# A change to a kernel

A Trainium2 kernel in raw Bass. Each change is traced through the code before it is run; then its result is given, and at the end why.

## The inputs

From the reference program:

~~~python
kernel_name = 'mk_adaln_attn_ffn_d1_seqx_r8_5ad9c4'
~~~

The reference program's inputs, by name, type and shape:

~~~text
x: float32 [128, 32, 256]
cond_2048: float32 [128, 256]
L0_cond_rms_weight: float32 [256]
L0_cond_Wk: float32 [256, 256]
L0_cond_Wo: float32 [256, 256]
L0_cond_ln_gamma: float32 [256]
L0_cond_ln_beta: float32 [256]
L0_attn_W_attn: float32 [256, 768]
L0_attn_b_attn: float32 [768]
L0_attn_W_proj: float32 [256, 256]
L0_attn_b_proj: float32 [256]
L0_cond2_W_ih: float32 [256, 768]
L0_cond2_W_hh: float32 [256, 768]
L0_cond2_b_ih: float32 [768]
L0_cond2_b_hh: float32 [768]
L0_ffn_weight: float32 [256, 256]
L0_ffn_scale_weight: float32 [256]
L0_ffn_bias: float32 [256]
~~~

## The kernel

This version passes the check below. Parts that the changes do not touch are left out, as marked.

~~~python
from contextlib import ExitStack
import numpy as np
import concourse.bass as bass
from concourse import mybir
ALU = mybir.AluOpType
ACT = mybir.ActivationFunctionType
AX_X = mybir.AxisListType.X
F32 = mybir.dt.float32
I32 = mybir.dt.int32
F32R = mybir.dt.float32r
B, S, E = 128, 32, 256
NH, HD = 32, 8
NBLK = 8
P = 128
C = E // P
TB = P // S
GT = 4
GB = GT * TB
# ... lines 19 to 28 stand in the diff
HT = TH * S
VW = NQ * HD
MASKED = -10000.0
EPS = 1e-6
SCALE = float(np.float32(1.0) / np.sqrt(np.float32(HD)))
QUADS = S // 4
# ... lines 35 to 41 stand in the diff
FILL_OFFSET = {("r", 0): 0, ("z", 0): 0, ("r", 1): 1, ("z", 1): 1, ("n", 0): 2, ("n", 1): 3}
V_GAMMA, V_BETA, V_BPROJ, V_FFNB, V_BIH, V_BHH, V_BQ, V_BK, V_BV = 0, 2, 4, 6, 8, 14, 20, 22, 24
# ... lines 44 to 46 left out
def shape_constants():
# ... lines 48 to 50 left out
    fill = np.tile(np.where(causal, 0.0, MASKED - (k - q) * slope), (TB, 1))
    keep = np.tile(causal.astype(np.float32), (TB, 1))
    key = np.tile(np.exp((np.arange(S) - (S - 1)) * slope), P // S)[:, None]
    member = np.zeros((P, MH), np.float32)
    share = np.zeros((P, GC), np.float32)
    for b in range(GB):
        for row in (b, LO_ROW + b):
# ... lines 58 to 69 stand in the diff
        def sb(name, shape, dt=F32):
            return ctx.enter_context(nc.sbuf_tensor(name, shape, dt))
        def sem(name):
            return ctx.enter_context(nc.semaphore(name))
        xf = sb("xf", [P, C, NG, S, GB])
        yT_r = [sb(f"yT_r{k}", [P, C, GC], F32R) for k in range(2)]
        mx = sb("mx", [P, 2, NH])
        rden = sb("rden", [P, NH])
        on = sb("on", [P, E])
# ... lines 79 to 107 left out
        w_ih = sb("w_ih", [P, C, 3 * E])
        w_hh = sb("w_hh", [P, C, 3 * E])
# ... lines 110 to 116 stand in the diff
        hT = sb("hT", [P, 2, C, B])
        w_qkv_r = [sb(f"w_qkv_r{k}", [P, C, 3 * E], F32R) for k in range(2)]
        with ExitStack() as first_group_only:
            w_qkv = first_group_only.enter_context(nc.sbuf_tensor("w_qkv", [P, C, 3 * E], F32))
            kw_ahead = first_group_only.enter_context(nc.sbuf_tensor("kw_ahead", [P, NG + 1, E], F32))
            blkT_odd = first_group_only.enter_context(nc.sbuf_tensor("blkT_odd", [P, C, GB, NBLK], F32))
# ... lines 123 to 135 stand in the diff
        rg = sb("rg", [P, C, B])
        zg = sb("zg", [P, C, B])
# ... lines 138 to 144 left out
        Q_COLS, K_COLS, V_COLS = (slice(m * E, (m + 1) * E) for m in range(3))
        ident = kst[:, K_ID:K_ID + P]
        keep = kst[:, K_KEEP:K_KEEP + S].bitcast(I32)
        key_factor = kst[:, K_KEY:K_KEY + 1]
# ... lines 149 to 154 stand in the diff
        ps_m = ctx.enter_context(nc.psum_tensor("ps_m", [P, 512], F32))
        ps_a = ctx.enter_context(nc.psum_tensor("ps_a", [P, 1024], F32))
        l_xf = [sem(f"l_xf{k}") for k in range(NG)]
# ... lines 158 to 164 left out
        zeroed = sem("zeroed")
# ... lines 166 to 171 left out
        kw_out = sem("kw_out")
# ... lines 173 to 192 left out
        z_done = sem("z_done")
# ... lines 194 to 210 left out
        q_mm = sem("q_mm")
        k_mm = sem("k_mm")
        v_mm = sem("v_mm")
# ... lines 214 to 227 stand in the diff
        o_norm = sem("o_norm")
        ot_mm = sem("ot_mm")
# ... lines 230 to 232 left out
        xo_out = sem("xo_out")
        w_ready = sem("w_ready")
# ... lines 235 to 255 left out
        stored = [[sem(f"stored{q}_{m}") for m in range(C)] for q in range(2)]
# ... lines 257 to 259 left out
        shift_ps = ps_s[:, 0:3 * C]
        bias_ps = ps_s[:, 3 * C:4 * C]
        warm_ps = ps_s[:, 512:768]
        def blkT(k):
            return (blkT_even, blkT_odd)[k % 2]
# ... lines 265 to 270 stand in the diff
            return kw_ahead[:, k + 1, :] if k else kw_first[:, 1, :]
        def keys_and_outs(k):
            return kw_ahead[:, k % 2:k + 2:k + 1 - k % 2, :] if k else kw_first[:, :, :]
        def x_group(g):
            return x_tok[bass.ds(g * GT, GT), :, :].rearrange("t p e -> p t e")
# ... lines 276 to 286 left out
        def halves(p):
            def view(a, h):
                return a[:, h * 512:(h + 1) * 512].rearrange("p (h k) -> p h k", k=S)
            return [(h, view(masked, h), view(sc[:, p, :], h), mx[:, p, h * NH // 2:(h + 1) * NH // 2])
                    for h in range(2)]
        @block.sync
        def _(sp):
            def load_x(k):
                sp.dma_start(xf[:, :, k, :, :].rearrange("p c t b -> p c (t b)"), x_feat[k]).then_inc(l_xf[k], DMA)
            load_x(0)
            sp.dma_start(w_kwo[:, :, :], wkwo).then_inc(l_kwo, DMA)
            sp.dma_start(row[:, :, :], rows).then_inc(l_small, DMA)
            sp.dma_start(vec[:, :], vecs).then_inc(l_small, DMA)
            sp.dma_start(kst[:, :], consts).then_inc(l_small, DMA)
            load_x(1)
            load_x(2)
            sp.dma_start(xg[:, :, :], x_group(0)).then_inc(l_xg, DMA)
            load_x(3)
            sp.dma_start(w_qkv[:, :, :], wqkv).then_inc(l_qkv, DMA)
            sp.dma_start(w_p[:, :, :], wp).then_inc(l_wp, DMA)
            for k in range(4, NG):
                load_x(k)
# ... lines 309 to 318 stand in the diff
            def load_v(k, half):
                for h in range(HG):
                    sp.dma_start(vbd[32 * h:32 * h + 32, h, half, :, :],
                                 v_dram[bass.ds(k, 1), half, h, :, :].rearrange("o (b s) n -> s (o b) n", b=TB)
# ... lines 323 to 336 stand in the diff
            def group_loads(g, norm_ahead):
# ... lines 338 to 348 stand in the diff
                sp.wait_ge(pv_mm, 4 * g + 2)
                load_v(g + 1, 0)
                sp.wait_ge(v_out, 2 * g + 4)
                save_v(g + 1, 1)
                sp.wait_ge(pv_mm, 4 * g + 4)
                sp.wait_ge(v_saved, 2 * DMA * g + 4 * DMA)
# ... lines 355 to 357 left out
            def store(f, m):
                sp.wait_ge(f_out, 4 * C * f + 4 * m + 4)
                sp.dma_start(out[f, :, m, :], ost[:, f % 2, m, :]).then_inc(stored[f % 2][m], DMA)
            def store_last(half):
                f = QUADS - 1
                cols = slice(2 * half * B, (2 * half + 2) * B)
                sp.wait_ge(f_out, 4 * C * f + 4 * half + 4)
                sp.dma_start(out[f, :, :, cols], ost[:, f % 2, :, cols]).then_inc(stored[f % 2][half], DMA)
# ... lines 366 to 370 left out
            for q in range(2):
                for m in range(C):
                    sp.wait_ge(stored[q][m], DMA * (QUADS // 2))
        @block.gpsimd
        def _(pool):
            nc.gpsimd.memset(oT[:, :, :], 0.0).then_inc(warm_zeros, 1)
            nc.gpsimd.memset(minus_half[:, :], -0.5).then_inc(pool_consts, 1)
# ... lines 378 to 384 stand in the diff
                pool.wait_ge(y_done, GT * k)
                nc.gpsimd.tensor_tensor(rstd[:, :], mv[:, :, 1], eps_t[:, :], ALU.add).then_inc(eps_added, 1)
                nc.gpsimd.tensor_tensor(centre[:, :], mv[:, :, 0], minus_one[:, :], ALU.mult).then_inc(mean_neg, 1)
# ... lines 388 to 391 left out
                nc.gpsimd.tensor_tensor(centre[:, :], centre[:, :], rstd[:, :], ALU.mult).then_inc(centre_done, 1)
# ... lines 393 to 397 left out
            def inverse_rms(j):
                cols = slice(CHAINS[j][0], CHAINS[j][-1] + 1)
# ... lines 400 to 416 left out
            def fill_ones():
# ... lines 418 to 420 left out
                nc.gpsimd.tensor_copy(ones[:, :, 0:HG], head_key.unsqueeze(1).to_broadcast([P, GT * TB * NQ, HG])
                                      ).then_inc(zeroed, 1)
# ... lines 423 to 431 left out
            fill_ones()
# ... lines 433 to 442 stand in the diff
                    xs = xf[:, c, bass.ds(g, 1), :, i * TB:(i + 1) * TB].rearrange("p o t b -> p (o b) t")
                    nc.gpsimd.tensor_tensor(xs, xo[:, c, :].rearrange("p (b t) -> p b t", b=TB), xs,
                                            ALU.add).then_inc(x1_out, 1)
            def rest_of_gru_weights(i):
# ... lines 447 to 449 left out
                nc.gpsimd.tensor_tensor(w_r[1], w, w_r[0], ALU.subtract).then_inc(w_lo, 1)
# ... lines 451 to 467 left out
        def _(act):
            def copy_out(dst, src):
                return nc.scalar.activation(dst, src, ACT.Copy)
            def cond_out(k):
# ... lines 472 to 474 left out
                copy_out(keys_and_outs(k), product_bank(k).rearrange("p (a e) -> p a e", a=2)).then_inc(kw_out, 1)
            def round_proj(k, bank, first=False):
# ... lines 477 to 481 left out
                copy_out(proj_r[0:MH, :], bank).then_inc(proj_hi, 1)
# ... lines 483 to 486 left out
            def normalise_tokens(k, tiles=range(GT)):
                act.wait_ge(std_done, k + 2 if k else tiles[0] // TH + 1)
                act.wait_ge(centre_done, k + 2 if k else tiles[0] // TH + 1)
                for i in tiles:
                    nc.scalar.activation(y[:, i, :], y[:, i, :], ACT.Identity, bias=centre[:, i:i + 1],
                                         scale=rstd[:, i:i + 1]).then_inc(y_done, 1)
# ... lines 493 to 529 stand in the diff
                    act.wait_ge(x1_out, C * n)
                for c in range(C):
                    nc.scalar.activation(xo[:, c, :], ps_m[:, E + c * P:E + (c + 1) * P], ACT.Identity,
                                         bias=b_out[:, c:c + 1], scale=1.0).then_inc(xo_out, 1)
            def attn_out(n):
                act.wait_ge(ot_mm, n + 1)
                copy_out(oT[:, :, :].rearrange("p c n -> p (c n)"), ps_m[:, 0:E]).then_inc(ot_out, 1)
            def round_weights(cols):
                for c in range(C):
                    nc.scalar.activation(w_qkv_r[0][:, c, cols], w_qkv[:, c, cols], ACT.Identity,
                                         scale=vec[:, V_GAMMA + c:V_GAMMA + c + 1]).then_inc(wqkv_hi, 1)
            act.wait_ge(warm_zeros, 1)
            copy_out(vbd[:, :, :, :, :].rearrange("p f h b n -> p (f h b) n"),
                     oT[:, 0, :].unsqueeze(1).to_broadcast([P, (HG + 1) * GH * TB, TH * VW])).then_inc(vbd_zero, 1)
            cond_out(0)
            act.wait_ge(l_small, 3 * DMA)
            copy_out(share_r[:, :], share).then_inc(share_ready, 1)
            copy_out(masked[:, :].rearrange("p (h k) -> p h k", k=S),
                     kst[:, K_FILL:K_FILL + S].unsqueeze(1).to_broadcast([P, NH, S])).then_inc(filled, 1)
# ... lines 549 to 562 left out
            act.wait_ge(b_qkv_done, 1)
# ... lines 564 to 572 stand in the diff
            normalise_tokens(1)
            cond_out(5)
            softmax_exp(0, 0)
            def tile_step(g, i):
                n = GT * g + i
                last_group = g + 1 == NG
                if i == 0 and not last_group:
                    round_y(g + 1, 0)
# ... lines 581 to 587 stand in the diff
                    cond_exp(2 + g // 2)
                if i == 0 and not last_group:
# ... lines 590 to 595 stand in the diff
                if i == 2 and not last_group:
                    v_half(g + 1, 0)
                    v_half(g + 1, 1)
                if i == 3 and g + 2 < NG:
# ... lines 600 to 606 left out
                if g == NG - 2 and i <= C:
                    if i == 0:
                        act.wait_ge(wqkv_lo, 3 * C)
                        act.wait_ge(proj_mm, NG)
                        act.wait_ge(w_ready, 2)
                    if i < C:
                        copy_out(w_ih_r[0][:, i, :], w_ih[:, i, :]).then_inc(w_hi, 1)
                    else:
                        copy_out(w_f_r[0][:, :, :], w_f[:, :, :]).then_inc(w_hi, 1)
# ... lines 616 to 620 left out
            def sigmoid(t, gate):
                dst, mm, done, b0 = {"r": (rg, g_r, s_r, 0), "z": (zg, g_z, s_z, 2)}[gate]
                act.wait_ge(mm, t + 1)
                for c in range(C):
                    nc.scalar.activation(dst[:, c, :], gate_part(gate, c, t), ACT.Sigmoid,
                                         bias=brz[:, b0 + c:b0 + c + 1]).then_inc(done, 1)
# ... lines 627 to 654 left out
        def _(dve):
# ... lines 656 to 662 left out
            def cond_sums(k):
                keys, col = block_keys(k), slice(k, k + 1)
# ... lines 665 to 669 left out
            def cond_mean(j):
                cols = slice(CHAINS[j][0], CHAINS[j][-1] + 1)
                dve.wait_ge(kw_red, 2 * CHAINS[j][-1] + 2)
                nc.vector.tensor_scalar(rinv[:, cols], ssq[:, cols], 1.0 / E, EPS, ALU.mult, ALU.add).then_inc(c_mean, 1)
            def cond_scores(j):
                cols = slice(CHAINS[j][0], CHAINS[j][-1] + 1)
# ... lines 676 to 681 left out
            def cond_shift(j):
                w, row_ps, cTv, top, _ = chain_rows(j)
# ... lines 684 to 688 left out
            def cond_normalise(j):
                w, _, cTv, _, total = chain_rows(j)
# ... lines 691 to 721 left out
            def add_proj(k, banks):
                for h in range(2):
                    add_proj_half(k, h, banks)
# ... lines 725 to 738 left out
            def centre_half(h):
                part = slice(h * TH, (h + 1) * TH)
                dve.wait_ge(std_done, h + 1)
                nc.vector.scalar_tensor_tensor(centre[:, part], mv[:, part, 0], -1.0, rstd[:, part],
                                               ALU.mult, ALU.mult).then_inc(centre_done, 1)
            def token_stats(k):
                for i in range(GT):
                    dve.wait_ge(z_done, 2 * k + i // 2 + 1)
# ... lines 747 to 754 left out
            def rest_of_weights(done, cols):
                for c in range(C):
                    dve.wait_ge(wqkv_hi, C * (done - 1) + c + 1)
                    nc.vector.scalar_tensor_tensor(
                        w_qkv_r[1][:, c, cols], w_qkv[:, c, cols], vec[:, V_GAMMA + c:V_GAMMA + c + 1],
                        w_qkv_r[0][:, c, cols], ALU.mult, ALU.subtract).then_inc(wqkv_lo, 1)
            def rest_of_y(k):
                for c in range(C):
                    dve.wait_ge(yt_hi, C * k + c + 1)
                    nc.vector.tensor_tensor(yT_r[1][:, c, :], ps_a[:, c * 512:(c + 1) * 512], yT_r[0][:, c, :],
                                            ALU.subtract).then_inc(yt_lo, 1)
            def all_biases():
                dve.wait_ge(beta_mm, 1)
# ... lines 768 to 778 stand in the diff
                                              ps_s[:, h * 512:(h + 1) * 512].rearrange("p (h k) -> p h k", k=S)
                                              ).then_inc(sc_out, 1)
            def softmax_max(n, p):
# ... lines 782 to 792 stand in the diff
                nc.vector.reciprocal(rden[:, :].rearrange("p (q s) -> p q s", s=HG),
                                     o5[:, :, HG, 0:HG]).then_inc(den_inv, 1)
                dve.wait_ge(den_inv, n + 1)
                nc.vector.tensor_tensor(
                    on[:, :].rearrange("p (s q d) -> p q s d", q=NQ, s=HG), o5[:, :, 0:HG, :],
                    rden[:, :].rearrange("p (q s) -> p q s", s=HG).unsqueeze(3).to_broadcast([P, NQ, HG, HD]),
                    ALU.mult).then_inc(o_norm, 1)
# ... lines 800 to 835 left out
            rest_of_weights(3, V_COLS)
# ... lines 837 to 850 stand in the diff
                                        ALU.mult).then_inc(w_ready, 1)
                nc.vector.tensor_tensor(brz[:, :], vec[:, V_BIH:V_BIH + 4], vec[:, V_BHH:V_BHH + 4],
                                        ALU.add).then_inc(w_ready, 1)
            def tile_step(g, i):
                n = GT * g + i
# ... lines 856 to 864 left out
                if n + 1 < NT:
                    softmax_mask(n + 1, (n + 1) % 2)
                if i == 0 and g + 1 < NG:
# ... lines 868 to 873 stand in the diff
                    keep_weights(2 + g // 2)
                if norm_ahead and i == 1:
                    select_blocks(g + 2)
                if norm_ahead and i == 2:
# ... lines 878 to 884 stand in the diff
                    mean_and_variance(g + 2)
                if n > 0 and n - 1 not in BY_POOL:
                    residual(n - 1, (n - 1) // GT, (n - 1) % GT)
# ... lines 888 to 896 left out
            def state(t):
# ... lines 898 to 901 left out
                for c in range(C):
                    dve.wait_ge(s_r, C * t + c + 1)
                    nc.vector.scalar_tensor_tensor(rg[:, c, :], ps_o[:, c * B:(c + 1) * B],
                                                   vec[:, V_BHH + 4 + c:V_BHH + 5 + c], rg[:, c, :],
                                                   ALU.add, ALU.mult).then_inc(rh_done, 1)
# ... lines 907 to 970 left out
        def _(pe):
            def block_product(k, c):
                bank = product_bank(k)
# ... lines 974 to 994 left out
            def spread_proj(k, banks):
                pe.wait_ge(proj_lo, k + 1)
                for i in range(GT):
                    last = nc.tensor.matmul(banks[:, i * E:(i + 1) * E], share_r[:, i * P:(i + 1) * P],
                                            proj_r[:, :], start=True, stop=True)
                    if i % 2:
                        last.then_inc(r_mm, 1)
            def transpose_y(k):
                pe.wait_ge(z_done, 2 * k + 2)
                if 2 <= k < NG - EARLY + 2:
                    pe.wait_ge(kw_out, k + EARLY - 1)
                for c in range(C):
                    for i in range(GT):
                        pe.wait_ge(y_done, GT * k + i + 1)
# ... lines 1009 to 1011 left out
            def transpose_first_y():
                pe.wait_ge(z_done, 2)
# ... lines 1014 to 1020 left out
            def first_keys():
                pe.wait_ge(yt_hi, C)
                for lo in range(2):
                    for m in range(C):
                        pe.wait_ge(yt_lo, C if lo else m + 1)
                        for a, b in (((0, 0), (1, 0)), ((0, 1),))[lo]:
                            for c in range(C):
                                last = nc.tensor.matmul(ps_a[:, m * GC:(m + 1) * GC],
                                                        w_qkv_r[a][:, c, E + m * P:E + (m + 1) * P], yT_r[b][:, c, :],
                                                        start=(a == b == c == 0), stop=(b == 1 and c == C - 1))
# ... lines 1031 to 1037 stand in the diff
                    for c in range(C):
                        last = nc.tensor.matmul(bank, w_qkv_r[a][:, c, first_col + m * P:first_col + (m + 1) * P],
                                                yT_r[b][:, c, :], start=(a == b == c == 0), stop=(b == 1 and c == C - 1))
                last.then_inc(done, 1)
            def project_v(k, h):
# ... lines 1043 to 1049 stand in the diff
            def norm_shift():
                for part in range(3):
# ... lines 1052 to 1057 left out
            def value_bias():
                pe.wait_ge(b_qkv_done, 1)
                for m in range(C):
                    for c in range(C):
                        last = nc.tensor.matmul(bias_ps[:, m:m + 1], w_p[:, c, m * P:(m + 1) * P],
                                                b_qkv[:, 2 * C + c:2 * C + c + 1], start=(c == 0), stop=(c == C - 1))
                last.then_inc(bv_mm, 1)
            def work_ahead(k, i, h):
                if i == 0:
                    pe.wait_ge(yt_hi, C * k + C)
# ... lines 1068 to 1105 stand in the diff
                for q in range(NQ):
# ... lines 1107 to 1120 stand in the diff
            def project_out(n):
                pe.wait_ge(ot_out, n + 1)
                for m in range(C):
                    for c in range(C):
                        last = nc.tensor.matmul(ps_m[:, E + m * P:E + (m + 1) * P], w_p[:, c, m * P:(m + 1) * P],
# ... lines 1126 to 1140 left out
            pe.wait_ge(kw_out, 1)
# ... lines 1142 to 1154 left out
            first_keys()
            cond_col(1)
# ... lines 1157 to 1173 stand in the diff
                for which in gates:
                    done = {"r": g_r, None: g_n, "z": g_z}[which]
                    col = {"r": 0, "z": E, None: 2 * E}[which]
# ... lines 1177 to 1183 left out
                    if not first:
                        last.then_inc(done, 1)
            def tile_step(g, i):
                n = GT * g + i
                last_group, norm_ahead = g + 1 == NG, g + 2 < NG
                if i == 0 and not last_group:
                    transpose_y(g + 1)
                if n + 1 < NT:
                    scores(n + 1, (n + 1) // GT, (n + 1) % GT)
                if n == 1:
                    pe.wait_ge(kw_out, EARLY)
# ... lines 1195 to 1203 stand in the diff
                    project_out(n - 1)
                if i == 0 and g in (0, 2):
                    cond_row(2 + g // 2)
                if i < 3 and not last_group:
# ... lines 1208 to 1217 stand in the diff
                probs_v(n, g, i)
                if n == NT - 1:
                    pe.wait_ge(l_gru, 4 * DMA)
                    pe.wait_ge(sc_out, 2 * NT)
# ... lines 1222 to 1227 left out
            def exact_product(dst, w_r, col, rhs_r, first=True):
                for c in range(C):
                    for a, b in ((0, 0), (0, 1), (1, 0)):
                        last = nc.tensor.matmul(dst, w_r[a][:, c, col:col + P], rhs_r[b][:, c, :],
                                                start=first, stop=(c == C - 1 and a == 1), skip_group_check=True)
                        first = False
# ... lines 1234 to 1256 left out
            def ffn(f, m):
# ... lines 1258 to 1260 left out
                exact_product(ps_m[:, :], w_f_r, m * P, [h[:, f % 2, :, :] for h in h_r]).then_inc(f_mm, 1)
            def ffn_last(half, bank):
                f = QUADS - 1
                cols = slice(2 * half * B, (2 * half + 2) * B)
                pe.wait_ge(h_lo, 4 * f + 2 * half + 2)
# ... lines 1266 to 1283 left out
                        ffn(f, 1)
                    from_input("n", 1, t + 1, (npre_done, C * t + 2))
# ... lines 1286 to 1292 stand in the diff
                from_input("n", m, 0, None).then_inc(n_filled, 1)
# ... lines 1294 to 1310 left out
def kernel(x, cond_2048, L0_cond_rms_weight, L0_cond_Wk, L0_cond_Wo, L0_cond_ln_gamma, L0_cond_ln_beta,
# ... lines 1312 to 1315 left out
    a = {k: np.asarray(v) for k, v in locals().items() if not k.startswith("b") or k.startswith("b_")}
    x, cond = a["x"], a["cond_2048"]
    wa, ba = a["L0_attn_W_attn"], a["L0_attn_b_attn"]
# ... lines 1319 to 1325 stand in the diff
        return v.reshape(-1, P).T
    vecs = np.concatenate([feature(a[n]) for n in (
        "L0_cond_ln_gamma", "L0_cond_ln_beta", "L0_attn_b_proj", "L0_ffn_bias", "L0_cond2_b_ih", "L0_cond2_b_hh")]
        + [feature(qk_cols(ba[0:E])[0]), feature(qk_cols(ba[E:2 * E])[0]), feature(v_cols(ba[2 * E:])[0])], 1)
    rows = np.stack([cond[1], a["L0_cond_rms_weight"], a["L0_ffn_scale_weight"]])
# ... lines 1331 to 1357 left out
~~~

## The check

Each version is built for the chip and then run in the instruction-level simulator with its race detector on. The run must end, and the outputs must be finite and agree with the reference within bounds. A version can fail by a data race, a semaphore race, a deadlock, NaN or inf, wrong values, a read of memory that it has not written, or a refusal by the build. The simulator fills memory that was never written with NaN and refuses most reads of bytes that still belong to an earlier tile.

## Change 1, to the kernel above

~~~diff
--- before.py
+++ after.py
@@ -19,10 +19,8 @@
 NG = B // GB
 NT = B // TB
 HG = 4
-RH = 2
-KH = P // RH // 8
 NQ = NH // HG
-HW = NQ // 2
+RQ = NQ // C
 GC = GT * P
 GH = 2
 TH = GT // GH
@@ -35,7 +33,7 @@
 CHAINS = ((0,), (1,), (2, 3, 4), (5, 6, 7))
 CW = max(len(c) for c in CHAINS)
 EARLY = 6
-BY_POOL = range(NT - GT, NT - 1)
+BY_POOL = range(NT - 1)
 DMA = 16
 LO_ROW = 32
 MH = LO_ROW + GB
@@ -58,12 +56,14 @@
             member[b * NBLK:(b + 1) * NBLK, row] = 1.0
             share[row, b * S:(b + 1) * S] = 1.0
     head_key = np.where(np.arange(P)[:, None] // S == np.arange(HG), key, 0.0)
-    return np.ascontiguousarray(np.concatenate([np.eye(P), fill, keep, key, member, share, head_key], 1
+    head_row = np.where(np.arange(P)[:, None] % HG == np.arange(HG), SCALE, 0.0)
+    return np.ascontiguousarray(np.concatenate([np.eye(P), fill, keep, key, member, share, head_key, head_row], 1
                                                ).astype(np.float32))
 K_ID, K_FILL, K_KEEP, K_KEY, K_MEMBER = 0, P, P + S, P + 2 * S, P + 2 * S + 1
 K_SHARE = K_MEMBER + MH
 K_HEAD_KEY = K_SHARE + GC
-NCONST = K_HEAD_KEY + HG
+K_HEAD_ROW = K_HEAD_KEY + HG
+NCONST = K_HEAD_ROW + HG
 def adaln_attn_gru_ffn(nc, x_tok, x_feat, cond_t, wkwo, wqkv, wp, wih, whh, wf, vecs, rows, consts, v_dram, out):
     ctx = ExitStack()
     with ctx:
@@ -110,7 +110,7 @@
         vec = sb("vec", [P, NVEC])
         brz = sb("brz", [P, 4])
         row = sb("row", [P, NROW, E])
-        bq = sb("bq", [P, C])
+        bq = sb("bq", [P, C, HG])
         b_qkv = sb("b_qkv", [P, 3 * C])
         b_out = sb("b_out", [P, C])
         kst = sb("kst", [P, NCONST])
@@ -123,13 +123,12 @@
         w_ih_r = [sb(f"w_ih_r{k}", [P, C, 3 * E], F32R) for k in range(2)]
         w_f_r = [sb(f"w_f_r{k}", [P, C, E], F32R) for k in range(2)]
         with ExitStack() as attention_only:
-            kbd = attention_only.enter_context(nc.sbuf_tensor("kbd", [P, C, KH, GC], F32))
+            qz = attention_only.enter_context(nc.sbuf_tensor("qz", [P, 2, C, GB, HG, S], F32))
             vbd = attention_only.enter_context(nc.sbuf_tensor("vbd", [P, HG + 1, GH, TB, TH * VW], F32))
-            qn = attention_only.enter_context(nc.sbuf_tensor("qn", [P, 2, C, GC], F32))
-            kn = attention_only.enter_context(nc.sbuf_tensor("kn", [P, C, GC], F32))
+            kn = attention_only.enter_context(nc.sbuf_tensor("kn", [P, 2, C, GC], F32))
             vn = attention_only.enter_context(nc.sbuf_tensor("vn", [P, GH, HG, TH * VW], F32))
             sc = attention_only.enter_context(nc.sbuf_tensor("sc", [P, 2, NH * S], F32))
-            pT = attention_only.enter_context(nc.sbuf_tensor("pT", [P, NQ, P], F32))
+            pT = attention_only.enter_context(nc.sbuf_tensor("pT", [P, NH * S], F32))
             xg = attention_only.enter_context(nc.sbuf_tensor("xg", [P, GT, E], F32))
             y = attention_only.enter_context(nc.sbuf_tensor("y", [P, GT, E], F32))
             masked = attention_only.enter_context(nc.sbuf_tensor("masked", [P, NH * S], F32))
@@ -149,6 +148,7 @@
         member = kst[:, K_MEMBER:K_MEMBER + MH]
         share = kst[:, K_SHARE:K_SHARE + GC]
         head_key = kst[:, K_HEAD_KEY:K_HEAD_KEY + HG]
+        head_row = kst[:, K_HEAD_ROW:K_HEAD_ROW + HG]
         ps_s = ctx.enter_context(nc.psum_tensor("ps_s", [P, 1024], F32))
         ps_t = ctx.enter_context(nc.psum_tensor("ps_t", [P, 1024], F32))
         ps_o = ctx.enter_context(nc.psum_tensor("ps_o", [P, 512], F32))
@@ -214,14 +214,12 @@
         q_out = sem("q_out")
         k_out = sem("k_out")
         v_out = sem("v_out")
-        k_in = [sem("k_in0"), sem("k_in1")]
         v_in = [sem("v_in0"), sem("v_in1")]
         sc_mm = sem("sc_mm")
         sc_out = sem("sc_out")
         sc_max = sem("sc_max")
-        sc_sub = [sem("sc_sub_dve"), sem("sc_sub_pool")]
+        sc_sub = sem("sc_sub")
         sc_exp = sem("sc_exp")
-        pt_mm = sem("pt_mm")
         pt_out = sem("pt_out")
         pv_mm = sem("pv_mm")
         den_inv = sem("den_inv")
@@ -265,6 +263,8 @@
         def product_bank(k):
             return {0: ps_a[:, 0:512], 1: ps_m[:, :], 2: ps_t[:, 0:512], 3: ps_t[:, 512:1024],
                     4: ps_s[:, 512:1024], 5: ps_m[:, :]}.get(k, ps_a[:, 0:512])
+        def value_bank(k, h):
+            return (ps_m[:, :], ps_a[:, 0:512])[h] if k == 0 else ps_t[:, h * 512:(h + 1) * 512]
         def block_keys(k):
             return kw_ahead[:, k % 2, :] if k else kw_first[:, 0, :]
         def block_outs(k):
@@ -309,10 +309,6 @@
             for dst, src in ((w_ih, wih), (w_hh, whh), (w_f, wf)):
                 sp.dma_start(dst[:, :, :], src).then_inc(l_gru, DMA)
             sp.dma_start(hT[:, 1, :, :], cond_t).then_inc(l_gru, DMA)
-            def load_k(k, half):
-                cols = slice(half * TH * P, (half + 1) * TH * P)
-                for h in range(KH):
-                    sp.dma_start(kbd[h:P:KH, :, h, cols], kn[h:P:KH, :, cols]).then_inc(k_in[half], DMA)
             def save_v(k, half):
                 sp.dma_start(v_dram[bass.ds(k, 1), half, :, :, :].rearrange("o h p n -> p (o h) n"),
                              vn[:, half, :, :]).then_inc(v_saved, DMA)
@@ -323,14 +319,11 @@
                                  ).then_inc(v_in[half], DMA)
             sp.wait_ge(z_done, 2)
             sp.dma_start(xg[:, :, :], x_group(1)).then_inc(l_xg, DMA)
+            sp.wait_ge(v_out, 1)
+            save_v(0, 0)
+            sp.wait_ge(v_out, 2)
+            save_v(0, 1)
             sp.wait_ge(zeroed, 1)
-            sp.wait_ge(k_out, C)
-            load_k(0, 0)
-            load_k(0, 1)
-            sp.wait_ge(v_out, 2)
-            save_v(0, 0)
-            save_v(0, 1)
-            sp.wait_ge(zeroed, 2)
             sp.wait_ge(v_saved, 2 * DMA)
             load_v(0, 0)
             load_v(0, 1)
@@ -338,11 +331,6 @@
                 if norm_ahead:
                     sp.wait_ge(z_done, 2 * g + 4)
                     sp.dma_start(xg[:, :, :], x_group(g + 2)).then_inc(l_xg, DMA)
-                sp.wait_ge(k_out, 2 * g + 4)
-                sp.wait_ge(sc_mm, 8 * g + 4)
-                load_k(g + 1, 0)
-                sp.wait_ge(sc_mm, 8 * g + 8)
-                load_k(g + 1, 1)
                 sp.wait_ge(v_out, 2 * g + 3)
                 save_v(g + 1, 0)
                 sp.wait_ge(v_saved, 2 * DMA * g + 3 * DMA)
@@ -378,7 +366,6 @@
             nc.gpsimd.memset(minus_one[:, :], -1.0).then_inc(pool_consts, 1)
             nc.gpsimd.memset(eps_t[:, :], EPS).then_inc(pool_consts, 1)
             nc.gpsimd.memset(proj_r[:, :].bitcast(F32), 0.0).then_inc(proj_zero, 1)
-            nc.gpsimd.memset(kbd[:, :, :, :], 0.0).then_inc(zeroed, 1)
             pool.wait_ge(pool_consts, 3)
             def inverse_std(k):
                 pool.wait_ge(bn_done, 2 * k + 4)
@@ -433,10 +420,10 @@
             inverse_rms(2)
             inverse_std(1)
             def softmax_shift(n):
-                _, kept, shifted, m = halves(n % 2)[1]
-                pool.wait_ge(sc_max, 2 * n + 2)
-                nc.gpsimd.tensor_tensor(shifted, kept, m.unsqueeze(2).to_broadcast([P, NH // 2, S]),
-                                        ALU.subtract).then_inc(sc_sub[1], 1)
+                for h, kept, shifted, m in halves(n % 2):
+                    pool.wait_ge(sc_max, 2 * n + h + 1)
+                    nc.gpsimd.tensor_tensor(shifted, kept, m.unsqueeze(2).to_broadcast([P, NH // 2, S]),
+                                            ALU.subtract).then_inc(sc_sub, 1)
             def residual(n, g, i):
                 for c in range(C):
                     pool.wait_ge(xo_out, C * (n - BY_POOL[0]) + c + 1)
@@ -493,37 +480,34 @@
             def round_y(k, c):
                 act.wait_ge(yt_mm, C * k + c + 1)
                 copy_out(yT_r[0][:, c, :], ps_a[:, c * 512:(c + 1) * 512]).then_inc(yt_hi, 1)
+            def q_part(k, m, hg):
+                act.wait_ge(q_mm, C * k + m + 1)
+                if m == hg == 0 and k >= 2:
+                    act.wait_ge(sc_mm, 2 * GT * (k - 1))
+                nc.scalar.activation(qz[:, k % 2, m, :, hg, :],
+                                     ps_t[:, m * GC:(m + 1) * GC].rearrange("p (b s) -> p b s", s=S), ACT.Identity,
+                                     bias=bq[:, m, hg:hg + 1], scale=head_row[:, hg:hg + 1]).then_inc(q_out, 1)
             def q_chunk(k, m):
-                act.wait_ge(q_mm, C * k + m + 1)
+                for hg in range(HG):
+                    q_part(k, m, hg)
+            def k_chunk(k, m):
+                act.wait_ge(k_mm, C * k + m + 1)
                 if m == 0 and k >= 2:
                     act.wait_ge(sc_mm, 2 * GT * (k - 1))
-                nc.scalar.activation(qn[:, k % 2, m, :], ps_a[:, m * GC:(m + 1) * GC], ACT.Identity,
-                                     bias=bq[:, m:m + 1], scale=SCALE).then_inc(q_out, 1)
-            def k_chunk(k, m):
-                act.wait_ge(k_mm, C * k + m + 1)
-                if m == 0 and k >= 1:
-                    for half in range(GH):
-                        act.wait_ge(k_in[half], KH * DMA * k)
-                nc.scalar.activation(kn[:, m, :], ps_a[:, m * GC:(m + 1) * GC], ACT.Identity,
+                nc.scalar.activation(kn[:, k % 2, m, :], ps_a[:, m * GC:(m + 1) * GC], ACT.Identity,
                                      bias=b_qkv[:, C + m:C + m + 1], scale=1.0).then_inc(k_out, 1)
             def v_half(k, half):
                 act.wait_ge(v_mm, 2 * k + half + 1)
                 if half == 0:
                     act.wait_ge(v_saved, 2 * DMA * k)
                 nc.scalar.activation(vn[:, half, :, :].rearrange("p h (t w) -> p t h w", t=TH),
-                                     ps_a[:, half * 512:(half + 1) * 512].rearrange("p (t h w) -> p t h w", t=TH, h=HG),
+                                     value_bank(k, half).rearrange("p (t h w) -> p t h w", t=TH, h=HG),
                                      ACT.Identity, scale=key_factor).then_inc(v_out, 1)
             def softmax_exp(n, p):
                 for h in range(2):
-                    act.wait_ge(sc_sub[h], n + 1)
+                    act.wait_ge(sc_sub, 2 * n + h + 1)
                     part = sc[:, p, h * 512:(h + 1) * 512]
                     nc.scalar.activation(part, part, ACT.Exp).then_inc(sc_exp, 1)
-            def probs_out(n):
-                for h in range(2):
-                    act.wait_ge(pt_mm, 2 * n + h + 1)
-                    act.wait_ge(pv_mm, n)
-                    copy_out(pT[:, h * HW:(h + 1) * HW, :].rearrange("p q n -> p (q n)"),
-                             ps_t[:, h * 512:(h + 1) * 512]).then_inc(pt_out, 1)
             def projection_out(n):
                 act.wait_ge(x1_mm, n + 1)
                 if n > BY_POOL[0]:
@@ -564,9 +548,11 @@
             k_chunk(0, 0)
             k_chunk(0, 1)
             cond_out(4)
+            act.wait_ge(w_ready, 1)
+            q_part(0, 0, 0)
             round_proj(1, proj_ps_1)
-            act.wait_ge(w_ready, 1)
-            q_chunk(0, 0)
+            for hg in range(1, HG):
+                q_part(0, 0, hg)
             q_chunk(0, 1)
             v_half(0, 0)
             v_half(0, 1)
@@ -581,7 +567,6 @@
                     round_y(g + 1, 1)
                 if n > 0:
                     attn_out(n - 1)
-                probs_out(n)
                 if i == 0 and not last_group:
                     k_chunk(g + 1, 0)
                 if i == 0 and g in (0, 2):
@@ -590,6 +575,7 @@
                     k_chunk(g + 1, 1)
                 if i == 1 and not last_group:
                     q_chunk(g + 1, 0)
+                if i == 2 and not last_group:
                     q_chunk(g + 1, 1)
                 if i == 1 and g + 2 < NG:
                     round_proj(g + 2, proj_ps)
@@ -768,11 +754,12 @@
                 nc.vector.tensor_tensor(b_qkv[:, :], shift_ps, vec[:, V_BQ:V_BQ + 3 * C],
                                         ALU.add).then_inc(b_qkv_done, 1)
                 dve.wait_ge(b_qkv_done, 1)
-                nc.vector.tensor_scalar(bq[:, :], b_qkv[:, 0:C], SCALE, None, ALU.mult).then_inc(w_ready, 1)
+                nc.vector.tensor_tensor(bq[:, :, :], b_qkv[:, 0:C].unsqueeze(2).to_broadcast([P, C, HG]),
+                                        head_row.unsqueeze(1).to_broadcast([P, C, HG]), ALU.mult).then_inc(w_ready, 1)
             def softmax_mask(n, p, first=False):
                 for h, kept, _, _ in halves(p):
                     if not first:
-                        dve.wait_ge(sc_sub[h], n)
+                        dve.wait_ge(sc_sub, 2 * n + h - 1)
                     dve.wait_ge(sc_mm, 2 * n + h + 1)
                     nc.vector.memset(carrier[:, h:h + 1], 0.0)
                     nc.vector.copy_predicated(kept, keep.unsqueeze(1).to_broadcast([P, NH // 2, S]),
@@ -782,11 +769,12 @@
                 for h, kept, _, m in halves(p):
                     dve.wait_ge(sc_out, 2 * n + h + 1)
                     nc.vector.tensor_reduce(m, kept, axis=AX_X, op=ALU.max).then_inc(sc_max, 1)
-            def softmax_shift(n, p):
-                _, kept, shifted, m = halves(p)[0]
-                dve.wait_ge(sc_max, 2 * n + 1)
-                nc.vector.tensor_tensor(shifted, kept, m.unsqueeze(2).to_broadcast([P, NH // 2, S]),
-                                        ALU.subtract).then_inc(sc_sub[0], 1)
+            def transpose_probs(n, p):
+                dve.wait_ge(pv_mm, n)
+                for h in range(2):
+                    cols = slice(h * 512, (h + 1) * 512)
+                    dve.wait_ge(sc_exp, 2 * n + h + 1)
+                    nc.vector.transpose(pT[:, cols], sc[:, p, cols]).then_inc(pt_out, 1)
             def normalise(n):
                 dve.wait_ge(pv_mm, n + 1)
                 o5 = ps_o[:, 0:NQ * 40].rearrange("p (q s d) -> p q s d", q=NQ, s=HG + 1)
@@ -837,14 +825,13 @@
             rest_of_proj(1, proj_ps_1)
             cond_sums(4)
             cond_mean(2)
-            add_proj(1, ps_t)
+            add_proj(1, ps_a)
             token_stats(1)
             mean_and_variance(1)
             cond_scores(2)
             dve.wait_ge(filled, 1)
             softmax_mask(0, 0, first=True)
             softmax_max(0, 0)
-            softmax_shift(0, 0)
             def gru_constants():
                 dve.wait_ge(l_gru, 4 * DMA)
                 nc.vector.tensor_tensor(w_f[:, :, :], w_f[:, :, :], row[:, R_FSC, :].unsqueeze(1).to_broadcast([P, C, E]),
@@ -868,6 +855,7 @@
                     rest_of_y(g + 1)
                 if norm_ahead and i == 2:
                     add_proj(g + 2, ps_a)
+                transpose_probs(n, n % 2)
                 if i == 0 and g == 2:
                     cond_scores(3)
                 if i == 1 and g in (0, 2):
@@ -878,7 +866,6 @@
                     token_stats(g + 2)
                 if n + 1 < NT:
                     softmax_max(n + 1, (n + 1) % 2)
-                    softmax_shift(n + 1, (n + 1) % 2)
                 if i == 0 and g in (0, 2):
                     cond_shift(2 + g // 2)
                 if norm_ahead and i == 2:
@@ -1031,7 +1018,7 @@
                         if lo:
                             last.then_inc(k_mm, 1)
             def project_qk(k, first_col, done, m):
-                bank = ps_a[:, m * GC:(m + 1) * GC]
+                bank = (ps_a if done is k_mm else ps_t)[:, m * GC:(m + 1) * GC]
                 for a, b in ((0, 0), (1, 0), (0, 1)):
                     if b == 1:
                         pe.wait_ge(yt_lo, C * k + C)
@@ -1043,7 +1030,8 @@
                 for i in (2 * h, 2 * h + 1):
                     for c in range(C):
                         for a, b in ((0, 0), (1, 0), (0, 1)):
-                            last = nc.tensor.matmul(ps_a[:, i * E:(i + 1) * E], yT_r[a][:, c, i * P:(i + 1) * P],
+                            last = nc.tensor.matmul(value_bank(k, h)[:, i % TH * E:(i % TH + 1) * E],
+                                                    yT_r[a][:, c, i * P:(i + 1) * P],
                                                     w_qkv_r[b][:, c, 2 * E:3 * E], start=(a == b == c == 0),
                                                     stop=(b == 1 and c == C - 1))
                 last.then_inc(v_mm, 1)
@@ -1068,38 +1056,34 @@
                     pe.wait_ge(yt_lo, C * k + h + 1)
                     project_qk(k, E, k_mm, h)
                 elif i == 1:
-                    pe.wait_ge(k_out, 2 * k + h + 1)
+                    if k > 0:
+                        pe.wait_ge(v_out, 2 * k)
                     project_qk(k, 0, q_mm, h)
                 elif i == 2:
-                    pe.wait_ge(q_out, 2 * k + h + 1)
-                    if 0 < k < NG - 1:
-                        pe.wait_ge(z_done, 2 * k + 2 + h + 1)
+                    if k > 0:
+                        pe.wait_ge(q_out, C * HG * k + HG * (h + 1))
+                    elif h == 1:
+                        pe.wait_ge(z_done, 3)
                     project_v(k, h)
             def scores(n, g, i, first=False):
-                pe.wait_ge(k_in[i // 2], KH * DMA * (g + 1))
-                pe.wait_ge(q_out, C * (g + 1))
+                pe.wait_ge(k_out, C * (g + 1))
+                pe.wait_ge(q_out, C * HG * (g + 1))
                 if not first:
                     pe.wait_ge(sc_out, 2 * n)
                 for c in range(C):
-                    for r in range(RH):
-                        rows = slice(r * P // RH, (r + 1) * P // RH)
-                        for b in range(TB):
-                            cols = slice(i * P + b * S, i * P + (b + 1) * S)
-                            out_cols = slice((r * C + c) * KH * S, (r * C + c + 1) * KH * S)
-                            last = nc.tensor.matmul(ps_s[b * S:(b + 1) * S, out_cols], qn[rows, g % 2, c, cols],
-                                                    kbd[rows, c, :, cols], start=True, stop=True,
-                                                    tile_position=(r * P // RH, b * S))
-                        if c == C - 1:
-                            last.then_inc(sc_mm, 1)
-            def transpose_probs(n, p, first=False):
-                for h in range(2):
-                    pe.wait_ge(sc_exp, 2 * n + h + 1)
-                    if not first:
-                        pe.wait_ge(pt_out, 2 * n - 1 + h)
-                    for q in range(HW):
-                        col = (h * HW + q) * P
-                        last = nc.tensor.transpose(ps_t[:, col:col + P], sc[:, p, col:col + P], ident)
-                    last.then_inc(pt_mm, 1)
+                    for b in range(TB):
+                        for r in range(RQ):
+                            rows = slice(r * P // RQ, (r + 1) * P // RQ)
+                            col = ((c * TB + b) * RQ + r) * S
+                            last = nc.tensor.matmul(
+                                ps_s[:, col:col + S],
+                                qz[rows, g % 2, c, i * TB + b, :, :].rearrange("p h s -> p (h s)"),
+                                kn[rows, g % 2, c, i * P + b * S:i * P + (b + 1) * S],
+                                start=True, stop=True, tile_position=(r * P // RQ, 0))
+                    last.then_inc(sc_mm, 1)
+            def prob_block(q, b):
+                col = ((q // RQ * TB + b) * RQ + q % RQ) * S
+                return slice(col, col + S)
             def probs_v(n, g, i):
                 pe.wait_ge(v_in[i // 2], HG * DMA * (g + 1))
                 pe.wait_ge(pt_out, 2 * n + 2)
@@ -1107,14 +1091,14 @@
                     for b in range(TB):
                         col = i % TH * VW + q * HD
                         last = nc.tensor.matmul(
-                            ps_o[32 * b:32 * b + 32, q * 40:(q + 1) * 40], pT[:, q, 32 * b:32 * b + 32],
+                            ps_o[32 * b:32 * b + 32, q * 40:(q + 1) * 40], pT[:, prob_block(q, b)],
                             vbd[:, :, i // TH, b, col:col + HD],
                             start=True, stop=True, tile_position=(0, 32 * b))
                 last.then_inc(pv_mm, 1)
             def transpose_attn(n):
                 pe.wait_ge(o_norm, n + 1)
                 if n - 1 in BY_POOL:
-                    pe.wait_ge(xo_out, C * (n - BY_POOL[0]))
+                    pe.wait_ge(xo_out, C * n)
                 for c in range(C):
                     last = nc.tensor.transpose(ps_m[:, c * P:(c + 1) * P], on[:, c * P:(c + 1) * P], ident)
                 last.then_inc(ot_mm, 1)
@@ -1157,17 +1141,19 @@
             pe.wait_ge(l_wp, DMA)
             value_bias()
             pe.wait_ge(wqkv_lo, 2 * C)
+            pe.wait_ge(kw_out, 4)
             work_ahead(0, 1, 0)
             pe.wait_ge(b_out_done, 1)
             batch_proj(1, proj_ps_1)
             work_ahead(0, 1, 1)
-            pe.wait_ge(kw_out, 4)
-            spread_proj(1, ps_t)
+            pe.wait_ge(k_out, C)
+            spread_proj(1, ps_a)
             pe.wait_ge(wqkv_lo, 3 * C)
             work_ahead(0, 2, 0)
             work_ahead(0, 2, 1)
             pe.wait_ge(kw_out, 5)
             scores(0, 0, 0, first=True)
+            pe.wait_ge(v_out, 1)
             block_products(5)
             def from_state(t, gates, first=False):
                 old = hT[:, (t + 1) % 2, :, :]
@@ -1195,9 +1181,8 @@
                 if n > 0:
                     transpose_attn(n - 1)
                 if norm_ahead and i == 2:
-                    pe.wait_ge(q_out, 2 * g + 4)
+                    pe.wait_ge(k_out, 2 * g + 4)
                     spread_proj(g + 2, ps_a)
-                transpose_probs(n, n % 2, first=(n == 0))
                 if i == 1 and g in (0, 2):
                     cond_col(2 + g // 2)
                 if n > 0:
@@ -1208,10 +1193,10 @@
                     work_ahead(g + 1, i, 0)
                     work_ahead(g + 1, i, 1)
                 if g + EARLY < NG and i == 3:
-                    pe.wait_ge(v_out, 2 * g + 4)
+                    pe.wait_ge(z_done, 2 * g + 6)
                     block_products(g + EARLY)
                 if norm_ahead and i == 1:
-                    pe.wait_ge(q_out, 2 * g + 3)
+                    pe.wait_ge(k_out, 2 * g + 3)
                     batch_proj(g + 2, proj_ps)
                 if i == 0 and g in (0, 2):
                     pe.wait_ge(c_sub, 3 + g // 2)
@@ -1286,7 +1271,6 @@
             from_state(0, (None,))
             pe.wait_ge(x1_out, C * (B // TB))
             from_input_exactly("r", 0).then_inc(g_r, 1)
-            pe.wait_ge(pt_out, 2 * NT)
             from_state(0, ("z",), first=True)
             pe.wait_ge(w_lo, C + 1)
             for m in range(C):
@@ -1319,7 +1303,7 @@
     def chunks(w):
         return w.reshape(C, P, -1).transpose(1, 0, 2)
     def qk_cols(w):
-        return w.reshape(-1, RH, C, KH, HD).transpose(0, 2, 1, 4, 3).reshape(-1, E)
+        return w.reshape(-1, NQ, HG, HD).transpose(0, 1, 3, 2).reshape(-1, E)
     def v_cols(w):
         return w.reshape(-1, NQ, HG, HD).transpose(0, 2, 1, 3).reshape(-1, E)
     def feature(v):
~~~

### Trace

1. Hunks in order.
- Constants: `RQ = NQ // C` = 4; `BY_POOL` becomes `range(31)`; `head_row` joins `kst`; `bq` becomes [P, C, HG].
- SBUF: `kbd` and `qn` go; `qz` [P,2,C,GB,HG,S] arrives; `kn` is doubled; `pT` is flat.
- Semaphores: `k_in` and `pt_mm` go; `sc_sub` becomes single.
- `value_bank`: `ps_m` and `ps_a` for k = 0, otherwise `ps_t`.
- SP: `load_k` is removed, the `zeroed` wait drops to 1.
- Pool: the `kbd` memset goes; both softmax shifts run here.
- ACT: `q_part` reads `ps_t`; `probs_out` is removed; `q_chunk(g+1, 1)` moves to i == 2.
- DVE: new `bq`, new `transpose_probs`, `add_proj(1, ps_a)`.
- PE: Q goes to `ps_t`, V to `value_bank`; `scores` is rewritten with four row tiles; waits are renumbered.
- Host: `qk_cols`.

2. Space. `qz` holds 2·2·16·4·32 = 8192 floats, 32 KiB. `kbd` with KH = 8 held 2·8·512 floats, also 32 KiB. `qn` frees 8 KiB and `kn` grows by 4 KiB, so the SBUF use of the `attention_only` tensors falls. PSUM tensors are unchanged.

3. Layout of `scores`. The column is `col = ((c * TB + b) * RQ + r) * S`. For c = 0, b = 0 the values r = 0..3 give columns 0, 32, 64, 96; c = 0 ends at column 511, and c = 1 covers 512..1023. So c picks the bank of `ps_s`. The stationary operand `qz[rows, ..., :, :]` is [32, 128] and the moving operand `kn[rows, ...]` is [32, 32]. The output `ps_s[:, col:col + S]` spans all 128 partitions. Both operands start at partition 32r, which matches `tile_position=(r * P // RQ, 0)`.

4. Do different row tiles write one bank together? The loop over r is innermost. Four consecutive matmuls carry tile positions (0,0), (32,0), (64,0), (96,0). All four write bank 0 of `ps_s` for c = 0, on all four quadrants, at 32 fp32 columns each. Only `last.then_inc(sc_mm, 1)` after the 16 matmuls of one c touches a semaphore, and no wait stands inside the loops. The Trainium skill, page "PSUM — Partial Sum Buffer", states that different row tiles cannot access one PSUM bank at the same time and that software must synchronise them. It records a collision error at four or more fp32 columns per matmul. The page "TensorE: Matmul & The Clock Gate" states that matmuls on distinct row groups run concurrently, starting a few nanoseconds apart, so program order does not separate them. The old code avoided this: `out_cols` began at `(r * C + c) * KH * S`, so r = 0 used columns 0..511 and r = 1 used 512..1023, one bank per row tile. The new indexing puts the row tile inside the bank. This is a PSUM bank conflict, met at `scores(0, 0, 0, first=True)` on the second matmul and in every later call.

5. Anything earlier in the prologue? Q now lands in `ps_t`, which held block products 2 and 3. `pe.wait_ge(kw_out, 4)` precedes `work_ahead(0, 1, 0)`, and four `cond_out` increments cover k = 0..3. `spread_proj(1, ps_a)` overwrites the keys after `pe.wait_ge(k_out, C)`, so both `k_chunk(0, m)` reads are done. `project_v(0, 1)` writes `ps_a[:, 0:512]` after `z_done` reaches 3, the first half of `add_proj(1, ps_a)`. `project_v(0, 0)` writes the whole of `ps_m` behind `wqkv_lo`; the last earlier reader of `ps_m` and the definition of `proj_ps_1` are left out. `block_products(5)` reuses `ps_m` after `pe.wait_ge(v_out, 1)`, the completion of `v_half(0, 0)`.

6. `zeroed`. With the `kbd` memset gone, `fill_ones` is the only printed incrementer, so `sp.wait_ge(zeroed, 1)` names it. The lines tying `fill_ones` to `vbd_zero` are left out.

7. First reads of new names. `qz[:, 0]` is written by 8 `q_part` calls over every m and hg and all 128 partitions; `scores` waits `q_out >= 8(g+1)`. `kn[:, k % 2]` is covered by `k_out >= 2(g+1)`. `bq` is read after `act.wait_ge(w_ready, 1)`. `head_row` comes with `kst`, behind `l_small`. For k = 2 the overwrite of slot 0 waits `sc_mm >= 8`, the last scores of group 0.

8. Softmax chain. Pool increments `sc_sub` twice per tile, h = 0 then h = 1. ACT waits 2n+h+1, which is 1, 2 for n = 0 and 63, 64 for n = 31. `softmax_mask(n)` waits 2n+h−1: for n = 1 the values 1, 2, the shifts of tile 0. `transpose_probs(n)` waits `pv_mm >= n` before overwriting `pT` and `sc_exp >= 2n+h+1` before reading. Does the pool shift of n+2 overwrite `sc[:, p]` before the DVE transpose of n has read it? In `tile_step` n+1 the mask of n+2 and its max follow that transpose, with `transpose_probs(n+1)` behind a `pv_mm >= n+1` wait in between. That wait implies `pt_out >= 2n+2`, and the max of n+2 comes after it, so the shift is ordered.

9. `ps_t` in steady state. `work_ahead(k, 1, h)` waits `v_out >= 2k`, the reads of V of group k−1. `work_ahead(k, 2, h)` waits `q_out >= 8k+4(h+1)`: for k = 1, 12 and 16. The value 16 needs `q_chunk(1, 1)` at ACT step i == 2, which needs only `q_mm >= 4` from step i == 1; no cycle there. The removed `pt_out` wait before the GRU guarded `ps_t`; the last V reads precede `pv_mm`, through `v_saved` and `v_in`.

10. `ps_a` in steady state. `spread_proj(g+2)` waits `k_out >= 2g+4`; `block_products` waits `z_done >= 2g+6`, both halves of `add_proj(g+2)`. With `BY_POOL[0]` = 0, `xo_out >= C*n` equals the old formula. The pool's call list for `residual` and `softmax_shift` is left out, so its order is not traced.

11. Values. After `qk_cols`, feature index is q·32 + d·4 + hg, so partition p % 4 selects hg, which `head_row` masks. Score rows are (hg, query s) and columns are keys; the 32×32 DVE transpose gives rows (hg, key), matching `vbd[32 * h:...]`. The maximum, however, is taken per score row, now per (hg, query) and block, which is right for softmax. `prob_block(5, 2)` = ((4+2)·4+1)·32 = 800, the column of c = 1, b = 2, r = 1. `vector.transpose` has SBUF operands with both dims multiples of 32.

12. Weighing. The semaphore renumbering and the data layout close on printed lines. The fault of step 4 holds on every schedule, because it lies in the order of the matmuls themselves, and it is met at the first `scores` call. The unprinted `ps_m` and pool orderings could add only a further race or a hang. The forecast is failure by a PSUM bank conflict between row tiles in `ps_s`.

Verdict before the run: it fails with a data race (chance of passing: 14 in 100).

### Result

The version failed with a data race.

~~~text
PsumBankConflict: PSUM bank conflict (core 0): PE WRITE(ps_s) and the earlier PE WRITE(ps_s) both use PSUM bank 0, partitions 0-31, and nothing orders them: the earlier instruction is PE instruction #113 and engine PE is only synchronized with PE instructions through #86. PSUM collision: two Tensor Engine matmuls from different row tiles (stationary operands at SBUF partitions 0 and 32, tiling mode 32x128) write the same PSUM bank quadrant (partitions 0-127 and 0-127) without ordering. The PE array runs different row tiles of one tiling mode concurrently; on trn2 this is NRT error 1004 (PSUM_COLLISION) at 4 or more fp32 columns per matmul and silently wrong sums at 1-2 columns.
Prior Instruction I-3876 :  PE Matmult wait:S[q_out]>=8 out=[dt.float32@ps_s_set:[[1024, 128], [1, 32]]] in=[dt.float32@kn_set:[[2048, 32], [1, 32]], dt.float32@qz_set:[[8192, 32], [1, 128]]] start_tensor_calc=True stop_tensor_calc=True tile_size=(32, 128) tile_position=(0, 0) 
Current Instruction I-3877 :  PE Matmult out=[dt.float32@ps_s_set+32:[[1024, 128], [1, 32]]] in=[dt.float32@kn_set+65536:[[2048, 32], [1, 32]], dt.float32@qz_set+262144:[[8192, 32], [1, 128]]] start_tensor_calc=True stop_tensor_calc=True tile_size=(32, 128) tile_position=(32, 0) 
~~~

## Trying a fix

Step 4 found it: #113 at `tile_position` (0, 0) and I-3877 at (32, 0) write bank 0 of `ps_s`, columns 0 and 32. Four row tiles share two banks, so columns alone cannot separate them; each must wait for its predecessor's completion within a bank.

~~~diff
--- before.py
+++ after.py
@@ -217,4 +217,5 @@
         v_in = [sem("v_in0"), sem("v_in1")]
         sc_mm = sem("sc_mm")
+        row_tile_mm = sem("row_tile_mm")
         sc_out = sem("sc_out")
         sc_max = sem("sc_max")
@@ -1072,7 +1073,9 @@
                     pe.wait_ge(sc_out, 2 * n)
                 for c in range(C):
-                    for b in range(TB):
-                        for r in range(RQ):
-                            rows = slice(r * P // RQ, (r + 1) * P // RQ)
+                    for r in range(RQ):
+                        rows = slice(r * P // RQ, (r + 1) * P // RQ)
+                        if r > 0:
+                            pe.wait_ge(row_tile_mm, (RQ - 1) * (C * n + c) + r)
+                        for b in range(TB):
                             col = ((c * TB + b) * RQ + r) * S
                             last = nc.tensor.matmul(
@@ -1081,5 +1084,5 @@
                                 kn[rows, g % 2, c, i * P + b * S:i * P + (b + 1) * S],
                                 start=True, stop=True, tile_position=(r * P // RQ, 0))
-                    last.then_inc(sc_mm, 1)
+                        last.then_inc(row_tile_mm if r < RQ - 1 else sc_mm, 1)
             def prob_block(q, b):
                 col = ((q // RQ * TB + b) * RQ + q % RQ) * S
~~~

Each bank now takes its row tiles one after another: the waits are 1, 2, 3 for c = 0 and 4, 5, 6 for c = 1 of tile 0, ending at 192. Each count is raised by earlier matmuls, so no cycle arises. `sc_mm` still rises twice per tile, and the patch adds one semaphore where the change freed four. The remaining risk is a fault hidden so far, in the rearranged `ps_m` and pool ordering whose lines are left out. Chance of passing: 80 in 100.

The patched version passed the check.

The run confirms that completion waits between row tiles in one bank remove the conflict, and it showed no further race or hang; the patched version was not run on a chip. The patch cures the fault and keeps the change's column layout. It gives up the overlap of row tiles within a bank: only r = 3 of c = 0 and r = 0 of c = 1 may still overlap. No other printed place needs the same mend.

## Why change 1 failed

The rule, in the message and in the Trainium skill page "PSUM — Partial Sum Buffer": different row tiles of one tiling mode may not write one bank quadrant unsynchronised. The old kernel was protected by `out_cols`, one bank per row tile.

A chip would be harmed (not run): page and message give error 1004 at four or more fp32 columns, and these matmuls write 32.

The trace in hindsight. Step 4 decided it, with step 3's columns. Steps 5, 6 and 10 rested on left-out lines (`ps_m` readers, `proj_ps_1`, `fill_ones`, the pool's call list, the `z_done` increments). Step 9's claim that the removed `pt_out` wait guarded `ps_t` was an inference about GRU code that is partly unprinted. The patched version touches none of those lines and showed no race or hang in the simulator. The trace named no second fault, and none appeared.

To carry over. When a change alters the output column formula or loop order of matmuls that carry different `tile_position` rows, compute the bank and quadrants for each row tile. Different row tiles of one tiling mode need separate banks or quadrants, or else a wait or an explicit drain that covers the earlier tile's completion; PE program order does not separate them.
